# A change to a kernel

A Trainium2 kernel in Tile for eight cores. Each change is traced through the code before it is run; then its result is given, and at the end why.

## The inputs

From the reference program:

~~~python
kernel_name = 'mk_decoder_preln_d1_seqx_r8_3c0315'
~~~

The reference program's inputs, by name, type and shape, before any split over the cores:

~~~text
x: bfloat16 [8, 128, 512]
ctx_4096: bfloat16 [8, 128, 512]
L0_attn_W_in: bfloat16 [2048, 512]
L0_attn_conv_w: bfloat16 [1024, 4]
L0_attn_conv_b: bfloat16 [1024]
L0_attn_W_x: bfloat16 [64, 1024]
L0_attn_W_dt: bfloat16 [1024, 32]
L0_attn_b_dt: bfloat16 [1024]
L0_attn_A_log: bfloat16 [1024, 16]
L0_attn_D: bfloat16 [1024]
L0_attn_W_out: bfloat16 [512, 1024]
L0_xattn_Wq: bfloat16 [4096, 512]
L0_xattn_Wk: bfloat16 [1024, 512]
L0_xattn_Wv: bfloat16 [1024, 512]
L0_xattn_Wd: bfloat16 [512, 4096]
L0_ffn_A_w: bfloat16 [512, 512]
L0_ffn_B_w: bfloat16 [512, 512]
L0_ffn_Wq_w: bfloat16 [16, 512]
L0_ffn_keys: bfloat16 [64, 16]
~~~

## The kernel

This version passes the check below.

~~~python
from concourse import mybir
import concourse.bass as bass
from concourse.libnrt import PhysicalAddress, get_dma_mask_from_physical, logical_to_physical_core_id
from concourse.masks import make_identity
AF = mybir.ActivationFunctionType
ALU = mybir.AluOpType
AX = mybir.AxisListType
BF = mybir.dt.bfloat16
F32 = mybir.dt.float32
PSUM = bass.MemoryType.PSUM
NEG = -1.0e30
GM = 3
SC_ = 128.0 ** -0.5
T = 128
CORES = ("core_a", "core_b", "hbm")
def input_shard_spec():
    return {"x": (CORES, None, None), "ctx_4096": (CORES, None, None)}
def kernel(tc, ins, outs):
    nc = tc.nc
    with tc.tile_pool(name="const", bufs=1) as cp, tc.tile_pool(name="accp", bufs=1, space=PSUM) as accp:
        _body(tc, nc, ins, outs, cp, accp)
def pairs(ap, n):
    return ap.unsqueeze(2).to_broadcast([128, n, 64, 2])
def _body(tc, nc, ins, outs, cp, accp):
    V, S, G, PE = nc.vector, nc.scalar, nc.gpsimd, nc.tensor
    SY = nc.sync
    p1_pool = tc.tile_pool(name="phase1", bufs=1)
    p1 = p1_pool.__enter__()
    ET = mybir.EngineType
    sched = tc.manual_schedule(engines={ET.PE, ET.Activation, ET.DVE, ET.Pool})
    sched.__enter__()
    x_in = cp.tile([T, 512], BF, name="x_in")
    SY.dma_start(x_in[:], ins["x"][0])
    w_in = p1.tile([128, 4, 2048], BF, name="w_in")
    def load_win(j):
        SY.dma_start_transpose(w_in[:, :, j * 512:(j + 1) * 512], ins["L0_attn_W_in"][j * 512:(j + 1) * 512, :])
    cb8 = p1.tile([8, 128], BF, name="cb8")
    S.dma_start(cb8[:], ins["L0_attn_conv_b"].rearrange("(b p) -> b p", p=128))
    cw8 = p1.tile([8, 128, 4], BF, name="cw8")
    S.dma_start(cw8[:], ins["L0_attn_conv_w"].rearrange("(b p) k -> b p k", p=128))
    wdt = p1.tile([128, 8, 32], BF, name="wdt")
    S.dma_start(wdt[:], ins["L0_attn_W_dt"].rearrange("(p j) r -> p j r", j=8))
    load_win(0)
    load_win(1)
    al = p1.tile([128, 8, 16], BF, name="al")
    SY.dma_start(al[:], ins["L0_attn_A_log"].rearrange("(b p) n -> p b n", p=128))
    wx = p1.tile([128, 8, 64], BF, name="wx")
    SY.dma_start_transpose(wx[:], ins["L0_attn_W_x"][:, :])
    load_win(2)
    wdtT = p1.tile([33, 1024], BF, name="wdtT")
    SY.dma_start(wdtT[32:33, :], ins["L0_attn_b_dt"].rearrange("(o c) -> o c", o=1))
    dsk8 = p1.tile([8, 128], BF, name="dsk8")
    SY.dma_start(dsk8[:], ins["L0_attn_D"].rearrange("(b p) -> b p", p=128))
    load_win(3)
    wr_q = cp.tile([16, 512], BF, name="wr_q")
    keys = cp.tile([64, 16], BF, name="keys")
    ctxT = cp.tile([128, 4, T], BF, name="ctxT")
    SY.dma_start_transpose(ctxT[:], ins["ctx_4096"][0])
    wk = cp.tile([128, 4, 1024], BF, name="wk")
    SY.dma_start_transpose(wk[:], ins["L0_xattn_Wk"][:, :])
    wout = p1.tile([128, 8, 512], BF, name="wout")
    SY.dma_start_transpose(wout[:], ins["L0_attn_W_out"][:, :])
    SY.dma_start(wr_q[:], ins["L0_ffn_Wq_w"][:, :])
    SY.dma_start(keys[:], ins["L0_ffn_keys"][:, :])
    wv = cp.tile([128, 4, 1024], BF, name="wv")
    SY.dma_start_transpose(wv[:], ins["L0_xattn_Wv"][:, :])
    wqn = p1.tile([128, 4 * GM, 512], BF, name="wqn")
    SY.dma_start(wqn[:], ins["L0_xattn_Wq"][0:GM * 512, :].rearrange("(h p) d -> p h d", p=128))
    wq = cp.tile([128, 4, 4096 - GM * 512], BF, name="wq")
    nq = (4096 - GM * 512) // 2
    for i in range(2):
        SY.dma_start_transpose(wq[:, :, i * nq:(i + 1) * nq], ins["L0_xattn_Wq"][GM * 512 + i * nq:GM * 512 + (i + 1) * nq, :])
    wd = cp.tile([128, 32, 512], BF, name="wd")
    for i in range(2):
        SY.dma_start_transpose(wd[:, i * 16:(i + 1) * 16, :], ins["L0_xattn_Wd"][:, i * 2048:(i + 1) * 2048])
    aw = cp.tile([128, 4, 512], BF, name="aw")
    SY.dma_start_transpose(aw[:], ins["L0_ffn_A_w"][:, :])
    bw = cp.tile([128, 4, 512], BF, name="bw")
    SY.dma_start_transpose(bw[:], ins["L0_ffn_B_w"][:, :])
    ident = cp.tile([128, 128], BF, name="ident")
    make_identity(nc, ident[:])
    ident_b = ident[:].rearrange("p (l t) -> p l t", t=2).unsqueeze(1)
    mask = cp.tile([128, 128], BF, name="mask")
    G.memset(mask[:], 0.0)
    G.affine_select(out=mask[:], in_=mask[:], compare_op=ALU.is_ge, fill=NEG, base=0,
                    pattern=[[-1, 128]], channel_multiplier=1)
    oneh = p1.tile([8, 8, 128], BF, name="oneh")
    G.memset(oneh[:], 1.0)
    G.affine_select(out=oneh[:], in_=oneh[:], compare_op=ALU.is_equal, fill=0.0, base=0,
                    pattern=[[-1, 8], [0, 128]], channel_multiplier=1)
    wz = cp.tile([128, 512], BF, name="wz")
    V.memset(wz[:], 0.0)
    nhalf = cp.tile([128, 4], F32, name="nhalf")
    V.memset(nhalf[:], -0.5)
    onesr = cp.tile([1, 128], BF, name="onesr")
    V.memset(onesr[:], 1.0)
    xpad = p1.tile([128, 8, T + 3], BF, name="xpad")
    V.memset(xpad[:, :, 0:3], 0.0)
    tsT = cp.tile([33, T], BF, name="tsT")
    V.memset(tsT[32:33, :], 1.0)
    epsr = cp.tile([1, 1], BF, name="epsr")
    V.memset(epsr[:], (32 * 1e-6) ** 0.5)
    dA = []
    for i in range(6):
        t = p1.tile([128, 4, T], F32, name=f"dA{i}")
        V.memset(t[:, :, 0:1], 0.0)
        dA.append(t)
    def layernorm_T(srcs, dstT, psA, psB, tag, gain=1.0, scaled=True):
        st = cp.tile([T, 12], F32, name=f"st_{tag}")
        mv = cp.tile([T, 2], F32, name=f"mv_{tag}")
        ve = cp.tile([T, 1], F32, name=f"ve_{tag}")
        rs = cp.tile([T, 1], F32, name=f"rs_{tag}")
        nb = cp.tile([T, 1], F32, name=f"nb_{tag}")
        xa = cp.tile([T, 256], BF, name=f"xa_{tag}")
        xb = cp.tile([T, 256], BF, name=f"xb_{tag}")
        V.bn_stats(st[:, 0:6], srcs[0])
        V.bn_stats(st[:, 6:12], srcs[1])
        V.bn_aggr(mv[:], st[:])
        if scaled:
            V.tensor_scalar(ve[:], mv[:, 1:2], 1e-5, None, op0=ALU.add)
            G.tensor_tensor(rs[:], ve[:], nhalf[:, 0:1], op=ALU.pow)
            V.scalar_tensor_tensor(nb[:], mv[:, 0:1], -1.0, rs[:], op0=ALU.mult, op1=ALU.mult)
            S.activation(xb[:], srcs[1], AF.Identity, bias=nb[:], scale=rs[:])
            V.tensor_scalar(xa[:], srcs[0], mv[:, 0:1], rs[:], op0=ALU.subtract, op1=ALU.mult)
        else:
            V.tensor_scalar(nb[:], mv[:, 0:1], -1.0, None, op0=ALU.mult)
            S.activation(xb[:], srcs[1], AF.Identity, bias=nb[:])
            V.tensor_scalar(xa[:], srcs[0], mv[:, 0:1], None, op0=ALU.subtract)
            V.tensor_scalar(ve[:], mv[:, 1:2], 1e-5, None, op0=ALU.add)
            G.tensor_tensor(rs[:], ve[:], nhalf[:, 0:1], op=ALU.pow)
        for x_, ps in ((xa, psA), (xb, psB)):
            for k in range(2):
                PE.transpose(ps[:, k, :], x_[:, k * 128:(k + 1) * 128], ident[:])
        V.tensor_scalar(dstT[:, 0:2, :], psA[:], gain, None, op0=ALU.mult)
        S.mul(dstT[:, 2:4, :], psB[:], gain)
        return rs
    def warm(ps, n):
        for _ in range(n):
            PE.matmul(ps, wz[:, 0:128], wz[:], start=True, stop=True)
    u = p1.tile([128, 8, T], BF, name="u")
    sg = p1.tile([128, 8, T], BF, name="sg")
    uT = p1.tile([T, 8, 128], BF, name="uT")
    xnT = p1.tile([128, 4, T], BF, name="xnT")
    dB = p1.tile([T, 16, T], BF, name="dB")
    Cbc = p1.tile([128, 16, T], BF, name="Cbc")
    negA = cp.tile([128, 8, 16], F32, name="negA")
    diag_cw = p1.tile([128, 32, 128], BF, name="diag_cw")
    diag_D = p1.tile([128, 8, 128], BF, name="diag_D")
    KT = cp.tile([128, 8, T], BF, name="KT")
    VV = cp.tile([T, 8, 128], BF, name="VV")
    QK = cp.tile([128, GM, 4, 4, T], BF, name="QK")
    wrT = cp.tile([128, 4, 64], BF, name="wrT")
    th = p1.tile([128, 4, T], BF, name="th")
    dtu = p1.tile([128, 8, T], BF, name="dtu")
    bankA = accp.tile([T, 512], F32, name="bankA")
    bankB = accp.tile([T, 512], F32, name="bankB")
    acc = [bankA[:, 0:256], bankB[:, 0:256]]
    def acc_mm(lhsT, rhs, start=False, stop=False):
        for j in range(2):
            PE.matmul(acc[j], lhsT, rhs[:, j * 256:(j + 1) * 256], start=start, stop=stop, skip_group_check=True)
    dt_pool = tc.tile_pool(name="dtp", bufs=1, space=PSUM)
    dtp = dt_pool.__enter__()
    dtPs = [dtp.tile([128, 4, T], F32, name=f"dtP{j}") for j in range(2)]
    wp_pool = tc.tile_pool(name="wp", bufs=3, space=PSUM)
    wpp = wp_pool.__enter__()
    pp = ptp = wpp
    if True:
        warm(bankA[:], 8)
        for h in range(2):
            PE.matmul(dtPs[h][:], cb8[:], oneh[:, h * 4:(h + 1) * 4, :], start=True, stop=False, skip_group_check=True)
        trA = ptp.tile([128, 2, T], BF, name="trA", tag="w")
        trB = ptp.tile([128, 2, T], BF, name="trB", tag="w")
        layernorm_T([x_in[:, 0:256], x_in[:, 256:512]], xnT, trA, trB, "a")
        prs = []
        def proj(h):
            pr = pp.tile([128, 4, T], F32, name="pr", tag="w")
            for b in range(4):
                for k in range(4):
                    c = (h * 4 + b) * 128
                    PE.matmul(pr[:, b, :], w_in[:, k, c:c + 128], xnT[:, k, :], start=(k == 0), stop=(k == 3))
            prs.append(pr)
        cst = ptp.tile([128, 4, 8], BF, name="cst", tag="w")
        for k in range(4):
            PE.transpose(cst[:, k, :], cw8[:, :, k], ident[0:8, 0:8])
        cw2 = p1.tile([128, 8, 4, 2], BF, name="cw2")
        V.tensor_copy(cw2[:], cst[:].rearrange("p k b -> p b k").unsqueeze(3).to_broadcast([128, 8, 4, 2]))
        cw2f = cw2[:].rearrange("p b k t -> p (b k) t")
        proj(0)
        def diag_build(h):
            V.tensor_tensor(diag_cw[:, h * 16:(h + 1) * 16, :].rearrange("p n (l t) -> p n l t", t=2),
                            ident_b.to_broadcast([128, 16, 64, 2]), pairs(cw2f[:, h * 16:(h + 1) * 16, :], 16), op=ALU.mult)
        diag_build(0)
        S.copy(xpad[:, 0:4, 3:], prs[0][:])
        trw = ptp.tile([32, 8, 128], BF, name="trw", tag="w")
        for j in range(8):
            PE.transpose(trw[:, j, :], wdt[:, j, :], ident[:])
        proj(1)
        diag_build(1)
        V.tensor_copy(xpad[:, 4:8, 3:], prs[1][:])
        G.tensor_scalar(negA[:], al[:], 80.0, None, op0=ALU.min)
        S.activation(negA[:], negA[:], AF.Exp)
        S.preload_act_table(AF.Silu)
        G.tensor_scalar(negA[:], negA[:], -1.0, None, op0=ALU.mult)
        V.tensor_copy(wdtT[0:32, :].rearrange("r (p j) -> r j p", j=8), trw[:])
        for h in range(2):
            pc = dtPs[h]
            for b in range(4):
                bb = h * 4 + b
                for j in range(4):
                    PE.matmul(pc[:, b, :], diag_cw[:, bb * 4 + j, :], xpad[:, bb, j:j + T], start=False,
                              stop=(b == 3 and j == 3), skip_group_check=True)
            S.activation(u[:, h * 4:(h + 1) * 4, :], pc[:], AF.Silu)
        pgs = []
        def gate(h, lo=0, hi=4):
            if lo == 0:
                pgs.append(dtPs[0] if h else pp.tile([128, 4, T], F32, name="pg", tag="w"))
            pg = pgs[h]
            for b in range(lo, hi):
                for k in range(4):
                    c = 1024 + (h * 4 + b) * 128
                    PE.matmul(pg[:, b, :], w_in[:, k, c:c + 128], xnT[:, k, :], start=(k == 0), stop=(k == 3))
        gate(0, 0, 2)
        sp = ptp.tile([T, 33], F32, name="sp", tag="w")
        PE.matmul(sp[:, 32:33], onesr[:], epsr[:], start=True, stop=True)
        for b in range(8):
            PE.matmul(sp[:, 0:32], u[:, b, :], wx[:, b, 0:32], start=(b == 0), stop=(b == 7))
        s4 = cp.tile([T, 4], F32, name="s4")
        r4 = cp.tile([T, 4], F32, name="r4")
        sq = cp.tile([T, 40], BF, name="sq")
        S.activation(sq[:, 0:33], sp[:, 0:33], AF.Square, scale=32.0 ** -0.5, accum_out=s4[:, 0:1])
        G.tensor_tensor(r4[:, 0:1], s4[:, 0:1], nhalf[:, 0:1], op=ALU.pow)
        sbc = ptp.tile([T, 32], F32, name="sbc", tag="w")
        for b in range(8):
            PE.matmul(sbc[:], u[:, b, :], wx[:, b, 32:64], start=(b == 0), stop=(b == 7))
        S.activation(sq[:, 0:16], sbc[:, 0:16], AF.Square, scale=0.25, accum_out=s4[:, 1:2])
        S.activation(sq[:, 16:32], sbc[:, 16:32], AF.Square, scale=0.25, accum_out=s4[:, 2:3])
        gate(0, 2, 4)
        S.activation(sg[:, 0:4, :], pgs[0][:], AF.Silu)
        V.tensor_scalar(s4[:, 1:3], s4[:, 1:3], 1e-6, None, op0=ALU.add)
        G.tensor_tensor(r4[:, 1:3], s4[:, 1:3], nhalf[:, 1:3], op=ALU.pow)
        tsn = cp.tile([T, 32], BF, name="tsn")
        V.tensor_scalar(tsn[:], sp[:, 0:32], r4[:, 0:1], None, op0=ALU.mult)
        S.preload_act_table(AF.Softplus)
        warm(bankA[:], 2)
        trt = ptp.tile([32, T], BF, name="trt", tag="w")
        PE.transpose(trt[:], tsn[:], ident[:])
        warm(bankA[:], 1)
        V.tensor_copy(tsT[0:32, :], trt[:])
        for b in range(8):
            PE.matmul(dtPs[b // 4][:, b % 4, :], wdtT[:, b * 128:(b + 1) * 128], tsT[:], start=True, stop=True)
        Bn2 = cp.tile([T, 16, 2], BF, name="Bn2")
        V.tensor_scalar(Bn2[:], sbc[:, 0:16].unsqueeze(2).to_broadcast([T, 16, 2]), r4[:, 1:2], None, op0=ALU.mult)
        Cn = cp.tile([T, 16], BF, name="Cn")
        V.tensor_scalar(Cn[:], sbc[:, 16:32], r4[:, 2:3], None, op0=ALU.mult)
        for h in range(2):
            S.activation(dtPs[h][:], dtPs[h][:], AF.Softplus)
        S.preload_act_table(AF.Exp)
    def dbuild(h):
        (G if h else V).tensor_tensor(dB[:, h * 8:(h + 1) * 8, :].rearrange("p n (l t) -> p n l t", t=2),
                        ident_b.to_broadcast([128, 8, 64, 2]), pairs(Bn2[:, h * 8:(h + 1) * 8, :], 8), op=ALU.mult)
    pcbs = {}
    def cbc_mm(q):
        if q < 2:
            pcb = wpp.tile([128, 4, T], F32, name="pcb", tag="w")
        else:
            pcb = (bankA if q == 2 else bankB)[:].rearrange("p (n t) -> p n t", n=4)
        for n in range(4):
            PE.matmul(pcb[:, n, :], Cn[:, q * 4 + n:q * 4 + n + 1].to_broadcast([T, 128]), ident[:], start=True, stop=True)
        pcbs[q] = pcb[:] if q < 2 else pcb
    def cbc_evac(q):
        (V.tensor_copy if q < 2 else S.copy)(Cbc[:, q * 4:(q + 1) * 4, :], pcbs.pop(q))
    trus = {}
    def dtu_mul(h):
        V.tensor_tensor(dtu[:, h * 4:h * 4 + 4, :], dtPs[h][:], u[:, h * 4:h * 4 + 4, :], op=ALU.mult)
    def dtu_tr(h):
        tru = wpp.tile([128, 4, T], BF, name="tru", tag="w")
        for b in range(4):
            PE.transpose(tru[:, b, :], dtu[:, h * 4 + b, :], ident[:])
        trus[h] = tru
    def dtu_evac(h):
        (S.copy if h else V.tensor_copy)(uT[:, h * 4:h * 4 + 4, :], trus.pop(h)[:])
    with tc.tile_pool(name="yp", bufs=1, space=PSUM) as ypp, tc.tile_pool(name="hs", bufs=3) as hp:
        ybank = ypp.tile([128, 4, T], F32, name="ybank")
        ws, hhs, pds, ys = {}, {}, {}, {}
        def W(s):
            b, q = divmod(s, 4)
            w = wpp.tile([128, 4, T], F32, name="w", tag="w")
            for _ in range(1 if s < 2 or s in (16, 21, 23) or s >= 25 else 2):
                PE.matmul(w[:], uT[:, b, :], dB[:, q * 4:(q + 1) * 4, :], start=True, stop=True)
            ws[s] = w
        def E(s):
            b, q = divmod(s, 4)
            for n in range(4):
                S.activation(dA[s % 6][:, n, 1:], dtPs[b // 4][:, b % 4, 1:], AF.Exp, scale=negA[:, b, q * 4 + n:q * 4 + n + 1])
        def SC(s):
            if s % 2 == 0:
                hhs[s // 2] = hp.tile([128, 8, T], BF, name="hh")
                pds[s // 2] = hp.tile([128, 8, T], BF, name="pd")
            o = hhs[s // 2][:, (s % 2) * 4:(s % 2) * 4 + 4, :]
            V.tensor_tensor_scan(o.rearrange("p n l -> p (n l)"), dA[s % 6][:].rearrange("p n l -> p (n l)"),
                                 ws.pop(s)[:].rearrange("p n l -> p (n l)"), 0.0, ALU.mult, ALU.add)
        def PM(eng, h, lo, hi):
            c = (h % 2) * 8
            eng.tensor_tensor(pds[h][:, lo:hi, :], hhs[h][:, lo:hi, :], Cbc[:, c + lo:c + hi, :], op=ALU.mult)
        def Y(h):
            b = h // 2
            if h % 2 == 0:
                ys[b] = ybank[:, b % 4, :]
                PE.matmul(ys[b], diag_D[:, b, :], u[:, b, :], start=True, stop=False)
            for n in range(8):
                PE.matmul(ys[b], ident[:], pds[h][:, n, :], start=False, stop=(h % 2 == 1 and n == 7))
        def YG(b):
            yg = hp.tile([128, T], BF, name="yg")
            if b < 4:
                V.tensor_tensor(yg[:], ys.pop(b), sg[:, b, :], op=ALU.mult)
            else:
                V.scalar_tensor_tensor(yg[:], ys.pop(b), 0.5, sg[:, b, :], op0=ALU.mult, op1=ALU.mult)
            acc_mm(yg[:], wout[:, b, :], stop=(b == 7))
        kps = {}
        def kv_mm(j):
            kp = dtPs[0]
            if j < 2:
                for g in range(4):
                    for k in range(4):
                        c = (j * 4 + g) * 128
                        PE.matmul(kp[:, g, :], wk[:, k, c:c + 128], ctxT[:, k, :], start=(k == 0), stop=(k == 3))
            else:
                for k in range(4):
                    PE.matmul(kp[:], ctxT[:, k, :], wv[:, k, (j - 2) * 512:(j - 1) * 512], start=(k == 0), stop=(k == 3))
            kps[j] = kp
        def kv_evac(j):
            dst = KT if j < 2 else VV
            S.copy(dst[:, (j % 2) * 4:(j % 2) * 4 + 4, :], kps.pop(j)[:])
        mps = {}
        def qk_mm(m):
            mp = wpp.tile([128, 4, T], F32, name="mp", tag="w") if 7 <= m < 10 else dtPs[m % 2]
            for k in range(4):
                PE.matmul(mp[:, k, :], wqn[:, m, k * 128:(k + 1) * 128], KT[:, m // 4, :], start=True, stop=True)
            mps[m] = mp
        def qk_evac(m):
            S.mul(QK[:, m // 4, :, m % 4, :], mps.pop(m)[:], SC_)
        dbuild(0)
        dbuild(1)
        cbc_mm(0)
        cbc_mm(1)
        cbc_evac(0)
        dtu_mul(0)
        dtu_tr(0)
        cbc_mm(2)
        cbc_mm(3)
        cbc_evac(1)
        dtu_evac(0)
        W(0)
        dtu_mul(1)
        W(1)
        E(0)
        E(1)
        csd = wpp.tile([128, 8], BF, name="csd", tag="w")
        PE.transpose(csd[:], dsk8[:], ident[0:8, 0:8])
        dsk2 = cp.tile([128, 8, 2], BF, name="dsk2")
        E(2)
        E(3)
        mw = {27: (0,), 28: (1, 2), 29: (3, 4), 30: (5,), 31: (6,)}
        for s in range(32):
            if s + 2 < 32:
                W(s + 2)
            if s + 4 < 32:
                E(s + 4)
            SC(s)
            if s == 5:
                acc_mm(ident[:], x_in[:], start=True)
            if s == 0:
                V.tensor_copy(dsk2[:], csd[:].unsqueeze(2).to_broadcast([128, 8, 2]))
                G.tensor_tensor(diag_D[:].rearrange("p n (l t) -> p n l t", t=2), ident_b.to_broadcast([128, 8, 64, 2]),
                                pairs(dsk2[:], 8), op=ALU.mult)
                cbc_evac(2)
            if s == 1:
                cbc_evac(3)
            if s == 7:
                dtu_tr(1)
            if s == 9:
                dtu_evac(1)
            if s == 14:
                gate(1)
            if s == 16:
                S.activation(th[:], pgs[1][:], AF.Tanh, scale=0.5)
            if s == 18:
                V.scalar_tensor_tensor(sg[:, 4:8, :], th[:], 1.0, pgs[1][:], op0=ALU.add, op1=ALU.mult)
            if s in (19, 21, 23, 25):
                kv_mm((s - 19) // 2)
            if s in (20, 22, 24, 27):
                kv_evac((s - 20) // 2)
            if (s % 4 == 3 and 4 < s < 31) or s == 30:
                YG((s + 1) // 4 - 2 if s < 30 else 6)
            if s % 2 == 1:
                h = s // 2
                if h < 15:
                    PM(G, h, 0, 8)
                if h >= 1:
                    Y(h - 1)
            for m in mw.get(s, ()):
                qk_mm(m)
                qk_evac(m)
        PM(V, 15, 0, 4)
        PM(V, 15, 4, 8)
        Y(15)
        for m in (7, 8):
            qk_mm(m)
            qk_evac(m)
        YG(7)
        qk_mm(9)
        qk_evac(9)
        qk_mm(10)
        qk_mm(11)
    wp_pool.__exit__(None, None, None)
    p1_pool.__exit__(None, None, None)
    p2_pool = tc.tile_pool(name="phase2", bufs=1)
    p2 = p2_pool.__enter__()
    fin = [p2.tile([T, 256], BF, name=f"fin{j}") for j in range(2)]
    every = [p2.tile([T, 7, 256], BF, name=f"every{j}") for j in range(2)]
    x2T = p2.tile([128, 4, T], BF, name="x2T")
    with tc.tile_pool(name="s_p", bufs=2, space=PSUM) as spp, \
            tc.tile_pool(name="t_p", bufs=1, space=PSUM) as tpp, tc.tile_pool(name="o_p", bufs=1, space=PSUM) as oopp, \
            tc.tile_pool(name="as", bufs=3, reuse_waits="tile") as ap:
        wps = spp.tile([128, 4, T], F32, name="wps", tag="sp_")
        warm(wps[:].rearrange("p a b -> p (a b)"), 2)
        tr2a = tpp.tile([128, 2, T], BF, name="tr2a", tag="t")
        tr2b = oopp.tile([128, 2, T], BF, name="tr2b", tag="oP")
        rs2 = layernorm_T(acc, x2T, tr2a, tr2b, "b", scaled=False)
        nrs2 = p2.tile([T, 1], F32, name="nrs2")
        V.tensor_scalar(nrs2[:], rs2[:], -1.0, None, op0=ALU.mult)
        qk_evac(10)
        qk_evac(11)
        for j in range(2):
            G.memset(every[j][:].bitcast(F32), 0.0)
        cc_cm = tc.collective(replica_groups=[list(range(8))], shared_outs=[every[0][:], every[1][:]], sems=2)
        cc = cc_cm.__enter__()
        qps = {}
        qTs, sps, Ps, sms, Pns, pTs, oTs, nss, nms = {}, {}, {}, {}, {}, {}, {}, {}, {}
        def S1(g, lo=0, hi=4):
            qp = dtPs[(g + 1) % 2]
            for h in range(lo, hi):
                c = ((g - GM) * 4 + h) * 128
                for k in range(4):
                    PE.matmul(qp[:, h, :], wq[:, k, c:c + 128], x2T[:, k, :], start=(k == 0), stop=(k == 3))
            qps[g] = qp
        def QT(g):
            qTs[g] = ap.tile([128, 4, T], BF, name="qT", bufs=4)
            V.tensor_scalar(qTs[g][:], qps.pop(g)[:], SC_, None, op0=ALU.mult)
        def S2(g):
            sp_ = spp.tile([T, 4, T], F32, name="sp_", tag="sp_")
            if g < GM:
                for k in range(4):
                    PE.matmul(sp_[:].rearrange("p h k -> p (h k)"), x2T[:, k, :], QK[:, g, k].rearrange("p h k -> p (h k)"), start=(k == 0), stop=(k == 3))
                sps[g] = sp_
                return
            q = qTs.pop(g)
            for h in range(4):
                PE.matmul(sp_[:, h, :], q[:, h, :], KT[:, g, :], start=True, stop=True)
            sps[g] = sp_
        def SM(g):
            sp_ = sps.pop(g)
            nm = ap.tile([T, 4], F32, name="nm")
            ns = nss[g] = ap.tile([T, 4, T], F32, name="ns")
            nms[g] = nm
            for h in range(4):
                V.tensor_tensor_reduce(ns[:, h, :], sp_[:, h, :], mask[:], nrs2[:], 3.0e38, ALU.add, ALU.min, nm[:, h:h + 1])
        def SE(g, lo=0, hi=4):
            ns, nm = nss[g], nms[g]
            if lo == 0:
                Ps[g] = ap.tile([T, 4, T], BF, name="P")
                sms[g] = ap.tile([T, 4], F32, name="sm")
            for h in range(lo, hi):
                S.activation(Ps[g][:, h, :], ns[:, h, :], AF.Exp, bias=nm[:, h:h + 1], scale=-1.0, accum_out=sms[g][:, h:h + 1])
        def NR(g):
            rc = ap.tile([T, 4, 2], BF, name="rc")
            with nc.allow_low_precision("softmax weights are rounded to bf16"):
                V.reciprocal(rc[:], sms.pop(g)[:].unsqueeze(2).to_broadcast([T, 4, 2]))
            Pns[g] = ap.tile([T, 4, T], BF, name="Pn")
            (G if g in NRP else V).tensor_tensor(Pns[g][:].rearrange("p n (l t) -> p n l t", t=2), Ps.pop(g)[:].rearrange("p n (l t) -> p n l t", t=2),
                            pairs(rc[:], 4), op=ALU.mult)
        def S3(g):
            pTp = tpp.tile([128, 4, T], BF, name="pTp", tag="t")
            Pn = Pns.pop(g)
            for h in range(4):
                PE.transpose(pTp[:, h, :], Pn[:, h, :], ident[:])
            pTs[g] = ap.tile([128, 4, T], BF, name="pT")
            V.tensor_copy(pTs[g][:], pTp[:])
        def S4(g):
            oP = dtPs[g // 4] if g in (3, 5) else oopp.tile([128, 4, T], F32, name="oP", tag="oP")
            PE.matmul(oP[:], VV[:, g, :], pTs.pop(g)[:], start=True, stop=True)
            oTs[g] = ap.tile([128, 4, T], BF, name="oT", bufs=6)
            (V.tensor_copy if g in ODV else S.copy)(oTs[g][:], oP[:])
        def S5(g, lo=0, hi=4):
            oT = oTs[g]
            for j, h in [(j, h) for j in range(2) for h in range(lo, hi)] if g == 7 else [(j, h) for h in range(lo, hi) for j in range(2)]:
                PE.matmul(acc[j], oT[:, h, :], wd[:, g * 4 + h, j * 256:(j + 1) * 256], start=False,
                          stop=(g == 7 and h == 3), skip_group_check=True)
        rw = {}
        def router_w(j):
            if j == 0:
                rw["t"] = spp.tile([16, 64], BF, name="trk", tag="sp_")
                PE.transpose(rw["t"][:], keys[:], ident[0:64, 0:64])
            elif j == 1:
                rw["k"] = p2.tile([16, 64], BF, name="kT")
                S.copy(rw["k"][:], rw["t"][:])
            elif j == 2:
                rw["p"] = spp.tile([128, 4, 64], F32, name="pw", tag="sp_")
                for k in range(4):
                    PE.matmul(rw["p"][:, k, :], wr_q[:, k * 128:(k + 1) * 128], rw["k"][:], start=True, stop=True)
            else:
                S.mul(wrT[:], rw["p"][:], 0.5)
        ODV = (4,)
        NRP = (0, 1, 2)
        LSE = (3, 4)
        S2(0)
        S2(1)
        for i in range(8):
            if i >= 2:
                NR(i - 2)
            SM(i)
            if i not in LSE:
                SE(i)
            if 1 <= i < 6:
                QT(i + 2)
            if 1 <= i < 7:
                S2(i + 1)
            if i >= 5:
                S5(i - 5, 2, 4)
            if i >= 3:
                S4(i - 3)
            if i in LSE:
                SE(i)
            if i == 3:
                S1(6, 0, 2)
            if 4 <= i < 7:
                S5(i - 4, 0, 2)
            if i == 4:
                S1(7, 0, 2)
            if i >= 2:
                S3(i - 2)
            if i + GM < 8:
                S1(i + GM, 2 * (i in (3, 4)))
        router_w(0)
        router_w(1)
        NR(6)
        S5(3)
        S5(4, 0, 2)
        S4(5)
        router_w(2)
        S3(6)
        NR(7)
        S5(4, 2, 4)
        S4(6)
        S5(5, 0, 2)
        S3(7)
        S5(5, 2, 4)
        S5(6, 0, 1)
        S4(7)
        S5(6, 1, 4)
        router_w(3)
        S5(7)
    dt_pool.__exit__(None, None, None)
    with tc.tile_pool(name="f_p", bufs=1, space=PSUM) as fp:
        x3T = p2.tile([128, 4, T], BF, name="x3T")
        tr3a = fp.tile([128, 2, T], BF, name="tr3a", tag="ta")
        tr3b = fp.tile([128, 2, T], BF, name="tr3b", tag="tb")
        zps = [fp.tile([T, 32, 8], F32, name=f"zp{j}") for j in range(2)]
        wps = fp.tile([T, 512], F32, name="wps", tag="wps")
        warm(wps[:], 5)
        rs3 = layernorm_T(acc, x3T, tr3a, tr3b, "c", gain=2.0, scaled=False)
        rp = fp.tile([T, 64], F32, name="rp", tag="rp")
        for k in range(4):
            PE.matmul(rp[:], x3T[:, k, :], wrT[:, k, :], start=(k == 0), stop=(k == 3))
        for j in range(2):
            for k in range(4):
                PE.matmul(zps[j][:].rearrange("p e r -> p (e r)"), x3T[:, k, :], aw[:, k, j * 256:(j + 1) * 256], start=(k == 0), stop=(k == 3))
        warm(wps[:], 3)
        m8 = p2.tile([T, 8], F32, name="m8")
        V.max(m8[:], rp[:])
        s1 = p2.tile([T, 64], F32, name="s1")
        V.match_replace(s1[:], m8[:], rp[:], -3.0e38)
        nmx = p2.tile([T, 1], F32, name="nmx")
        V.tensor_scalar(nmx[:], m8[:, 0:1], -1.0, rs3[:], op0=ALU.mult, op1=ALU.mult)
        ex = p2.tile([T, 64], F32, name="ex")
        S.activation(ex[:], rp[:], AF.Exp, bias=nmx[:], scale=rs3[:])
        zs = [p2.tile([T, 32, 8], BF, name=f"zs{j}") for j in range(2)]
        for j in range(2):
            S.activation(zs[j][:], zps[j][:], AF.Identity, scale=rs3[:])
        m8b = p2.tile([T, 8], F32, name="m8b")
        V.max(m8b[:], s1[:])
        s2 = p2.tile([T, 64], F32, name="s2")
        V.match_replace(s2[:], m8b[:], s1[:], -3.0e38)
        gt = p2.tile([T, 64, 2], BF, name="gt")
        den = p2.tile([T, 1], F32, name="den")
        V.scalar_tensor_tensor(gt[:], s2[:].unsqueeze(2).to_broadcast([T, 64, 2]), -3.0e38,
                               ex[:].unsqueeze(2).to_broadcast([T, 64, 2]), op0=ALU.is_le, op1=ALU.mult, accum_out=den[:])
        rd = p2.tile([T, 1], F32, name="rd")
        V.reciprocal(rd[:], den[:])
        diag_r = p2.tile([T, T], BF, name="diag_r")
        zg = p2.tile([T, 64, 8], BF, name="zg")
        zgf = zg[:].rearrange("p e r -> p (e r)")
        tr4s = [fp.tile([128, T], F32, name=f"tr4{j}", tag=t) for j, t in enumerate(("ta", "tb", "rp", "wps"))]
        zT = p2.tile([128, 4, T], BF, name="zT")
        for j in range(2):
            V.tensor_tensor(zg[:, j * 32:(j + 1) * 32, :].rearrange("p e (r t) -> p e r t", t=2),
                            zs[j][:].rearrange("p e (r t) -> p e r t", t=2),
                            gt[:, j * 32:(j + 1) * 32, :].unsqueeze(2).to_broadcast([T, 32, 4, 2]), op=ALU.mult)
            if j == 0:
                V.tensor_scalar(diag_r[:], ident[:], rd[:], 2.0, op0=ALU.mult, op1=ALU.mult)
            for k in range(2):
                c = (2 * j + k) * 128
                PE.matmul(tr4s[2 * j + k][:], zgf[:, c:c + 128], diag_r[:], start=True, stop=True)
        for k in range(4):
            (S.copy if k % 2 else V.tensor_copy)(zT[:, k, :], tr4s[k][:])
        for j in range(2):
            for k in range(4):
                PE.matmul(acc[j], zT[:, k, :], bw[:, k, j * 256:(j + 1) * 256], start=False, stop=(k == 3), skip_group_check=True)
            (S.copy if j == 0 else V.tensor_copy)(fin[j][:], acc[j])
    for arm in tc.SwitchCoreId([ET.Pool]):
        rank = arm.logical % 8
        root = logical_to_physical_core_id(arm.logical - rank, arm.node_id_4)
        to = PhysicalAddress.from_phys(root, node_id=arm.node_id_4)
        if rank:
            for j in range(2):
                cc.remote_dma(every[j][:, rank - 1, :], fin[j][:], remote_sem=cc.sems[j], pid=to.pnc, routing_id=to.rid,
                              dma_engine_mask=get_dma_mask_from_physical(arm.pa.phys, root))
        else:
            cc.wait_entry_barrier(synchronizes=[every[0][:], every[1][:]])
            n = sum(bin(get_dma_mask_from_physical(logical_to_physical_core_id(arm.logical + r, arm.node_id_4), root)).count("1")
                    for r in range(1, 8))
            for j in range(2):
                cc.wait_inc(cc.sems[j], n, acquire=[every[j][:]])
    cc_cm.__exit__(None, None, None)
    sched.__exit__(None, None, None)
    for j in range(2):
        SY.dma_start(out=outs[0][0, :, j * 256:(j + 1) * 256], in_=fin[j][:])
    for j in range(2):
        SY.dma_start(out=outs[0][1:8, :, j * 256:(j + 1) * 256].rearrange("r p f -> p r f"), in_=every[j][:])
    p2_pool.__exit__(None, None, None)
~~~

## The check

Each version is built for the chip and then run in the instruction-level simulator with its race detector on. The run must end, and the outputs must be finite and agree with the reference within bounds. A version can fail by a data race, a semaphore race, a deadlock, NaN or inf, wrong values, a read of memory that it has not written, or a refusal by the build. The simulator fills memory that was never written with NaN and refuses most reads of bytes that still belong to an earlier tile. Tile gives a tile its slot at its first write; tiles of one tag take their slots in the order in which the code first writes them, while other ready work may be reordered; a deadlock over slots is found when the kernel is built.

## Change 1, to the kernel above

~~~diff
--- before.py
+++ after.py
@@ -64,7 +64,7 @@
     SY.dma_start(keys[:], ins["L0_ffn_keys"][:, :])
     wv = cp.tile([128, 4, 1024], BF, name="wv")
     SY.dma_start_transpose(wv[:], ins["L0_xattn_Wv"][:, :])
-    wqn = p1.tile([128, 4 * GM, 512], BF, name="wqn")
+    wqn = cp.tile([128, 4 * GM, 512], BF, name="wqn")
     SY.dma_start(wqn[:], ins["L0_xattn_Wq"][0:GM * 512, :].rearrange("(h p) d -> p h d", p=128))
     wq = cp.tile([128, 4, 4096 - GM * 512], BF, name="wq")
     nq = (4096 - GM * 512) // 2
@@ -333,7 +333,7 @@
             S.copy(dst[:, (j % 2) * 4:(j % 2) * 4 + 4, :], kps.pop(j)[:])
         mps = {}
         def qk_mm(m):
-            mp = wpp.tile([128, 4, T], F32, name="mp", tag="w") if 7 <= m < 10 else dtPs[m % 2]
+            mp = wpp.tile([128, 4, T], F32, name="mp", tag="w") if 7 <= m < 9 else dtPs[m % 2]
             for k in range(4):
                 PE.matmul(mp[:, k, :], wqn[:, m, k * 128:(k + 1) * 128], KT[:, m // 4, :], start=True, stop=True)
             mps[m] = mp
@@ -360,7 +360,7 @@
         dsk2 = cp.tile([128, 8, 2], BF, name="dsk2")
         E(2)
         E(3)
-        mw = {27: (0,), 28: (1, 2), 29: (3, 4), 30: (5,), 31: (6,)}
+        mw = {27: (0,), 28: (1, 2), 29: (3, 4), 30: (5,)}
         for s in range(32):
             if s + 2 < 32:
                 W(s + 2)
@@ -404,14 +404,14 @@
         PM(V, 15, 0, 4)
         PM(V, 15, 4, 8)
         Y(15)
-        for m in (7, 8):
+        for m in (6, 7):
             qk_mm(m)
             qk_evac(m)
         YG(7)
+        qk_mm(8)
+        qk_evac(8)
         qk_mm(9)
-        qk_evac(9)
         qk_mm(10)
-        qk_mm(11)
     wp_pool.__exit__(None, None, None)
     p1_pool.__exit__(None, None, None)
     p2_pool = tc.tile_pool(name="phase2", bufs=1)
@@ -429,8 +429,8 @@
         rs2 = layernorm_T(acc, x2T, tr2a, tr2b, "b", scaled=False)
         nrs2 = p2.tile([T, 1], F32, name="nrs2")
         V.tensor_scalar(nrs2[:], rs2[:], -1.0, None, op0=ALU.mult)
+        qk_evac(9)
         qk_evac(10)
-        qk_evac(11)
         for j in range(2):
             G.memset(every[j][:].bitcast(F32), 0.0)
         cc_cm = tc.collective(replica_groups=[list(range(8))], shared_outs=[every[0][:], every[1][:]], sems=2)
@@ -514,6 +514,8 @@
         NRP = (0, 1, 2)
         LSE = (3, 4)
         S2(0)
+        qk_mm(11)
+        qk_evac(11)
         S2(1)
         for i in range(8):
             if i >= 2:
~~~

### Trace

1. Hunks in order.
   - `wqn` moves from pool `p1` to `cp`: same shape [128, 12, 512] BF, same DMA.
   - `qk_mm` takes a `wpp` tile (tag "w") only for m = 7, 8; m = 9 now goes to `dtPs[1]`.
   - `mw` loses 31: (6,).
   - The tail loop becomes m = 6, 7; after `YG(7)` come mm/evac 8, then mm 9 and mm 10.
   - The deferred evacuations become 9 and 10.
   - `qk_mm(11)` and `qk_evac(11)` sit between `S2(0)` and `S2(1)`.

2. Does `wqn` still fit? It holds 12·512·2 = 12288 bytes per partition. In phase 1 both pools are open, so the sum of `cp`, `p1` and `hs` is unchanged by the move. That sum is near the limit, but the same bytes are only counted under another pool. In phase 2, `cp` grows. Its large parts: `wd` 32768, `wq` 20480, `wk` and `wv` 16384, `QK` 12288, `aw` and `bw` 8192, the rest about 14 KB: roughly 104 KB, with `wqn` about 116 KB. `p2` is about 15 KB and `as` about 25.6 KB (`qT` 4096, `ns` 6144, `P`/`Pn`/`pT` 9216, `oT` 6144). The total of about 157 KB lies far below the roughly 208 KiB that the Trainium skill's SBUF page gives as usable.

3. Is `wqn` read after its memory is given back? `qk_mm(11)` is written after `p1_pool.__exit__`, and `p2` takes `p1`'s space. `wqn` is now in `cp`, open until `kernel` returns. The other operand, `KT`, is `cp.tile`, and the destination `QK` is also in `cp`. The new lifetime covers the late read.

4. Does the late call name a closed PSUM pool? For m = 11, `7 <= m < 9` is false, so `wpp.tile` is not called and `dtPs[1]` is chosen. `dt_pool.__exit__` comes only after `S5(7)`. The function's names remain bound after the `with` ends. Closed.

5. `dtPs` use by hand. m = 0 at s = 27 writes `dtPs[0]` after `kv_evac(3)`, as `kv_evac` precedes the `mw` loop in that trip. m = 1 at s = 28 writes `dtPs[1]`, whose last `E(31)` was at s = 27. Then 2, 3, 4, 5 alternate, each followed by its evacuation. s = 31 now issues none. m = 6 takes `dtPs[0]` after evac 4; m = 7 and 8 take `wpp` slots. m = 9 takes `dtPs[1]` after evac 5; m = 10 takes `dtPs[0]` after evac 6. Their evacuations come later, and nothing writes either bank between: the layernorm transposes use `tr2a`/`tr2b`, the warm matmuls `wps`. m = 11 takes `dtPs[1]`, written after `qk_evac(9)` in the code, so Tile gives it the WAR wait.

6. Does anything overwrite bank 1 before evac 11? `S1(3)` at i = 0 uses `dtPs[(3+1)%2]` = `dtPs[0]`, after `qk_evac(10)`. `S1(4)` at i = 1 uses `dtPs[1]`, after `qk_evac(11)` in the code. WAR is tracked on both. PE writing against ScalarE reading one bank is serialized by that wait.

7. Is every `QK` block written before its read? `S2(0)` reads m 0–3, done in the loop. `S2(1)` reads 4–7: 4, 5 from the loop, 6, 7 from the tail. `S2(2)`, at i = 1, reads 8–11: evac 8 in the tail, 9 and 10 after the layernorm, 11 just before `S2(1)`. Each m occurs once in mm and evac, so no `mps.pop` fails. `QK` is filled for all g < 3.

8. Can the fixed queue orders form a cycle? PE: mm 9, mm 10, warm, LN transposes, `S2(0)`, mm 11, `S2(1)`. ScalarE: LN Identity, LN mul, evac 9, 10, 11, `SE(0)`. mm 11 waits for evac 9, which waits only for mm 9 and earlier ScalarE work. LN mul waits for transposes ahead of mm 11 on PE. `SM(0)` on VectorE needs `S2(0)` and `nrs2`, neither of which depends on mm 11. No edge points backward.

9. Slots of tag "w" and "sp_". One fewer `mp` tile asks for a "w" slot; m = 7 and 8 reuse slots whose `w` tiles have been read by scans before the tail. For "sp_" (2 bufs), `wps`, then `S2(0)`, then `S2(1)` in the slot of `wps`, which only warm matmuls on PE touch. mm 11 takes no slot there.

10. Flags: each m has four matmuls with start and stop into disjoint column quarters. By the Trainium skill's PSUM page, first_mm clears bits, not data, so earlier quarters survive. The long-lived accumulation lies in `bankA`/`bankB`, other banks, so its bits are untouched. K = 128 rows, N = 128 columns, fp32 output: legal operands. `S.mul` from PSUM into BF SBUF is the existing form.

11. Weighing: no fault stands. The riskiest access is `qk_mm(11)` reading `wqn` after phase 1 has closed; `wqn = cp.tile(...)` closes it, with `qk_evac(9)` and `qk_evac(11)` ordering bank `dtPs[1]`. The forecast is a pass with the same values.

Verdict before the run: it passes the check (chance of passing: 94 in 100).

### Result

The version passed the check.

## Why change 1 passed

A near version deadlocked:

~~~text
concourse.bass_interp.DeadlockException: Deadlock detected!
Core 0, ins I-1041, BassTilePoolBoundary (release boundary of pool phase1) from kernel.py::416 deadlocked waiting for instruction I-1102, InstMatmult from kernel.py::338 to complete in instruction I-1041
Core 0, ins I-1041, BassTilePoolBoundary (release boundary of pool phase1) from kernel.py::416 deadlocked waiting for instruction I-1104, InstMatmult from kernel.py::338 to complete in instruction I-1041
Core 0, ins I-1041, BassTilePoolBoundary (release boundary of pool phase1) from kernel.py::416 deadlocked waiting for instruction I-2738, BassTileRelease from test.py::544 to start in instruction I-1041
[cut]
~~~

From that version to this one:

~~~diff
--- before.py
+++ after.py
@@ -65,5 +65,5 @@
     wv = cp.tile([128, 4, 1024], BF, name="wv")
     SY.dma_start_transpose(wv[:], ins["L0_xattn_Wv"][:, :])
-    wqn = p1.tile([128, 4 * GM, 512], BF, name="wqn")
+    wqn = cp.tile([128, 4 * GM, 512], BF, name="wqn")
     SY.dma_start(wqn[:], ins["L0_xattn_Wq"][0:GM * 512, :].rearrange("(h p) d -> p h d", p=128))
     wq = cp.tile([128, 4, 4096 - GM * 512], BF, name="wq")
~~~

The easiest place to break is the read of `wqn` by `qk_mm(11)`, written after `p1_pool.__exit__(None, None, None)`. The line `wqn = cp.tile([128, 4 * GM, 512], BF, name="wqn")` keeps it right: `cp` stays open through `kernel`, so the phase1 boundary need not wait for those matmuls.

The near version differs only in taking `wqn` from `p1`. Its message has the release boundary of pool phase1, I-1041, waiting for matmuls I-1102 and I-1104 and for the tile release I-2738. By the diff's line numbers, `kernel.py::416` is `p1_pool.__exit__(None, None, None)` and `kernel.py::338` is the `PE.matmul` line of `qk_mm`. The matmuls carry later ids than the boundary, and `qk_mm(11)` is the only call of `qk_mm` written after that exit, so they are two of its four; the release is likely that of `wqn`.

The rest of the cycle is likely this, since the message is cut. `x2T` comes from `p2`, which follows phase1 and needs its boundary; `S2(0)` reads `x2T`; under `manual_schedule` the PE queue holds `S2(0)` ahead of `qk_mm(11)`. So the boundary waits for the matmuls, and they wait for the boundary.

The rule comes from the message: a pool's release boundary waits for the last accessors of its tiles, even those written after the exit. With `wqn` in `cp`, phase1's remaining `wqn` edge is gone, and `dtPs[1]` is ordered by `qk_evac(9)` before and `qk_evac(11)` after.

The trace in hindsight. The forecast was right. Step 3 decided it: `wqn` is in `cp`, open to the end, so the late read is covered. It asked whether memory was given back; the near version shows the other form of that fault, a boundary waiting for the late reader. Step 8 traced engine queues for a cycle but left the phase1 boundary out of its edges; with `wqn` in `cp`, its conclusion still holds. The bank parities, the `QK` order and the space sums recount as written. The result settles the slot, queue-order and fit doubts for the simulator; no chip run is shown.

To carry over. When a manually scheduled instruction is moved past a pool's exit, check that every tile it reads belongs to a pool still open there; otherwise the pool's boundary waits for it, and it may sit in its queue behind work that needs the next pool.
